# A change to a kernel

A Trainium2 kernel in raw Bass. Each change is traced through the code before it is run; then its result is given, and at the end why.

## The inputs

The reference program's inputs, by name, type and shape:

~~~text
L0_attn_hidden_states: float32 [1, 1024, 512]
L0_attn_Wq: float32 [4096, 512]
L0_attn_bq: float32 [4096]
L0_attn_Wk: float32 [1024, 512]
L0_attn_bk: float32 [1024]
L0_attn_Wv: float32 [1024, 512]
L0_attn_bv: float32 [1024]
L0_attn_Wo: float32 [512, 4096]
L0_attn_M: float32 [8, 128, 128]
L0_attn_z: float32 [8, 128]
L0_ffn_ln_w: float32 [512]
L0_ffn_gate_w: float32 [1792, 512]
L0_ffn_up_w: float32 [1792, 512]
L0_ffn_down_w: float32 [512, 1792]
L1_attn_Wqkv: float32 [512, 544]
L1_attn_Wo: float32 [512, 512]
L1_ffn_base_W: float32 [512, 512]
L1_ffn_gate_W: float32 [28, 512]
L1_ffn_lora_A: float32 [28, 8, 512]
L1_ffn_lora_B: float32 [28, 512, 8]
~~~

## The kernel

This version passes the check below. Parts that the changes do not touch are left out, as marked.

~~~python
from contextlib import ExitStack
import numpy as np
import concourse.bass as bass
from concourse import mybir
F32 = mybir.dt.float32
F32R = mybir.dt.float32r
BF16 = mybir.dt.bfloat16
U32 = mybir.dt.uint32
ALU = mybir.AluOpType
ACT = mybir.ActivationFunctionType
X = mybir.AxisListType.X
P = 128
S = 1024
HID = 512
NT = S // P
KC = HID // P
BANK = 512
LN_EPS = 1e-5
H0, D0, G0 = 8, 128, 4
DEN_EPS = 1e-6
INNER = 1792
NJ = INNER // P
RMS_EPS = 1e-5
HALF = 4
WCH = 2 * KC * P + HID
GW, UW, DW = 0, KC * P, 2 * KC * P
RAW_BUFS = 3
WBUFS = 3
WO_BUFS = 6
HEADS_AT = (0, 2, 5, 8)
FOLD_BANKS = (4, 5, 7, 4, 5, 7, 5, 7)
H1, D1 = 32, 16
PAIRS = H1 // 2
# ... lines 34 to 46 stand in the diff
NE, RANK, SCALING = 28, 8, 2.0
ER = NE * RANK
LG = NE + ER
PHASES = 4
def split12(v):
    v = np.asarray(v, np.float32)
    hi = ((v.view(np.uint32) + np.uint32(0x800)) & np.uint32(0xFFFFF000)).view(np.float32)
    return hi, (v - hi).astype(np.float32)
def constants():
    slopes = ((2.0 ** (-(2.0 ** -2.0))) ** np.arange(1, H1 + 1, dtype=np.float64)).astype(np.float32)
    s_hi, s_lo = split12(slopes)
    pos = np.arange(S, dtype=np.float32)
    a_hi, a_lo = split12(-(s_hi[None, :] * pos[:, None]))
    w0 = -(s_lo[None, :] * pos[:, None])
    b_hi, b_lo = split12(w0)
    one = np.ones((S, 1), np.float32)
    q_bias = np.stack([one * s_hi, a_hi, a_lo, one * s_lo, b_hi, b_lo], -1)
    q_rows = np.zeros((D1, 2, PAIRS, SPAN), np.float32)
    q_rows[:2 * BIAS_ROWS] = q_bias.reshape(2, SPAN, PAIRS, 2 * BIAS_ROWS).transpose(3, 0, 2, 1)
    k_bias = np.stack([pos, one[:, 0], one[:, 0], pos, one[:, 0], one[:, 0]], -1)
    k_rows = np.zeros((D1, 2, S), np.float32)
    for p in range(2):
# ... lines 69 to 75 stand in the diff
    c = np.arange(P)
    later = np.where(c[None, :] > c[:, None], np.float32(-1e30), np.float32(0))
    masks = np.stack([np.eye(P, dtype=np.float32), later, later.T])
    return {
        "c_ident": np.eye(P, dtype=np.float32),
        "c_masks": masks.transpose(1, 0, 2),
        "c_rows": rows,
        "c_krows": k_rows.reshape(2 * D1, 2, SPAN),
        "c_kpick": k_pick,
        "c_w0": w0,
        "c_iota": np.tile(np.arange(NE, dtype=np.float32), (P, 1)),
    }
def score_pieces(t):
    kw = (t + 1) * P
    out = []
    if kw <= BANK:
        n = BANK // kw
        for j in range(0, PAIRS, n):
            out += [(p, j, n, 0, kw, 0) for p in range(2)]
    else:
        rest = kw - BANK
        n = BANK // rest
        for j in range(0, PAIRS, n):
# ... lines 99 to 114 stand in the diff
    scores = len(slots)
    for e in range(2 * (NT + 3)):
        slots.append([None, None, None, None, None, e])
    for slot in slots:
# ... lines 119 to 125 stand in the diff
        even = max((due[t] - done) / (4 * (start[t] - LEAD) - n) for t in range(2, NT) if 4 * (start[t] - LEAD) > n)
        credit += even
        take = min(int(credit + 1e-6), len(left))
        credit -= take
        slots[n // 4][3][n % 4] = left[:take]
        left = left[take:]
        done += take
    for last in left:
        slots[start[NT - 1] - LEAD][3][0].append(last)
    enter, busy, at = [], set(), 0
    for t in range(NT):
        at = max(at, (t + 1) * (t + 2) - 1 + 2)
        enter.append(at)
        busy |= set(range(at, at + 6))
        at += 6
    halfway = enter[:NT - 1] + [start[NT - 1] + NT + 1]
    busy.add(halfway[NT - 1])
    turn3 = []
    for t in range(NT):
# ... lines 145 to 148 left out
        turn3.append(at)
    for t in range(NT):
        for q in range(2):
            slots[start[t] + (q + 1) * (t + 1)][4][3].append((t, f"copy{q}"))
# ... lines 153 to 163 left out
        for step, after, place in steps:
            slots[enter[t] + after][4][place].append((t, step))
        for step, after, place in steps3:
            slots[turn3[t] + after][4][place].append((t, step))
    assert turn3[NT - 1] + 1 < scores + 2 * (NT - 1)
    turned3_before = [[sum(at < e for at in turn3) for e in half] for half in (halfway, enter)]
    projected_before = [sum(e < at for e in enter) for at in turn3]
# ... lines 171 to 173 left out
def build(nc, A, out):
    ctx = ExitStack()
    with ctx:
# ... lines 177 to 216 left out
        def at(name, start, kb, shape, dt=F32):
            size = int(np.prod(shape[1:])) * mybir.dt.size(dt)
            assert start + int(kb * kib) + size <= b_at + room, (name, start + kb * kib + size - b_at - room)
# ... lines 220 to 254 left out
        qt = at("qt", c_at, 0, [P, PAIRS, S], F32R)
        kt = at("kt", c_at, 74, [STK, 2, S], F32R)
        kv = at("kv", c_at, 64, [P, SPAN])
        qh = at("qh", c_at, 82, [P, CHUNKS, SPAN], F32R)
        ql = at("ql", c_at, 118, [P, CHUNKS, SPAN], F32R)
        rows = at("rows", c_at, 110, [P, 2 * CHUNK_ROWS], F32R)
        k_rows = nt_hi[0:2 * D1].rearrange("r h k n -> r h (k n)")
        wo1_raw = at("wo1_raw", c_at, 66, [P, KC, HID])
# ... lines 263 to 287 left out
        id_in, bq_in, row_in, m_in, tab_in = map(sem, ("id_in", "bq_in", "row_in", "m_in", "tab_in"))
# ... lines 289 to 291 left out
        wkv_in, wo1_in, lb_in = sem("wkv_in"), sem("wo1_in"), sem("lb_in")
        wf_in, we_in = wq_in[0:RAW_BUFS], wq_in[RAW_BUFS:RAW_BUFS + 2]
        pre_var, pre_rstd, nx_ready, tr_done, nt_hi_ready, nt_ready = (
            sems(n, PHASES) for n in ("pre_var", "pre_rstd", "nx_ready", "tr_done", "nt_hi_ready", "nt_ready"))
# ... lines 296 to 309 left out
            sem, ("wkv_hi_ready", "wkv_ready", "wo1_hi_ready", "wo1_ready"))
        kv_done, kv_copied, k_hi_ready, k_ready, v_turned, v_ready, pads_ready = map(
            sem, ("kv_done", "kv_copied", "k_hi_ready", "k_ready", "v_turned", "v_ready", "pads_ready"))
        q_done, q_hi_ready, q_low_ready, rows_ready, qrow_in, kt_in = map(
            sem, ("q_done", "q_hi_ready", "q_low_ready", "rows_ready", "qrow_in", "kt_in"))
        q_in = sems("q_in", CHUNKS)
        s1_done, s1_read, shift_ready, shift_t_ready = map(sem, ("s1_done", "s1_read", "shift_ready", "shift_t_ready"))
        shift_in = sems("shift_in", 2)
        s2_done, p_ready, pv_done, o_read = map(sem, ("s2_done", "p_ready", "pv_done", "o_read"))
        bg_o, bg_o_read, bg_a, at_hi_ready, bg_a_read = map(sem, ("bg_o", "bg_o_read", "bg_a", "at_hi_ready", "bg_a_read"))
        we_hi_ready, we_ready, lb_hi_ready, lb_ready = map(sem, ("we_hi_ready", "we_ready", "lb_hi_ready", "lb_ready"))
        l3_done, gap_ready, gap_exp, hs_ready, ht_done, ht_hi_ready, ht_ready = map(
            sem, ("l3_done", "gap_ready", "gap_exp", "hs_ready", "ht_done", "ht_hi_ready", "ht_ready"))
        out_sem = sem("out_sem")
        slots, turned3_before, projected_before, normed_before = attention_slots()
# ... lines 325 to 337 stand in the diff
            return nh == 1 and k0 + kw == (t + 1) * P
        def s1_bank(use):
            return S1[use % S1_BUFS]
        def s2_bank(use):
            return S2[use % S2_BUFS] if use < last_use else S2_LAST[(use - last_use) % len(S2_LAST)]
        def wo0(h):
            b = h % WO_BUFS
            return wo0_raw[:, b] if b < 4 else wo0_more[b - 4][:]
        def wq_piece(w, i):
            return w[:, i % KC, i // KC * HID:(i // KC + 1) * HID]
        def cols(t):
            return slice(t * P, (t + 1) * P)
        def span(h):
            return slice(h * SPAN, (h + 1) * SPAN)
        def pairs(n):
            return slice(4 * (n % CHUNKS), 4 * (n % CHUNKS) + 4)
        def q_high_of(n):
            return qh[:, n] if n < CHUNKS else mt_hi[:, n % CHUNKS, span(0)]
        def q_low_of(n):
            return ql[:, n] if n < CHUNKS else mt_lo[:, n % CHUNKS, span(0)]
        def tile_transpose(p, t):
            if p in (1, 2):
                return mt_hi[:, :, cols(t)], mt_lo[:, :, cols(t)]
            if p == 3:
                return qt[:, 0:KC, cols(t)], qt[:, KC:2 * KC, cols(t)]
# ... lines 363 to 367 left out
        def f32(ap):
            return ap.bitcast(F32)
        block = ctx.enter_context(nc.Block())
        @block.sync
        def _(sp):
            def tile_in(t):
                sp.dma_start(x[:, t, :], A["x"][0, cols(t), :]).then_inc(x_in[t], 16)
            def wq_piece_in(i):
                sp.dma_start(wq_piece(wq_raw, i), wq_piece(A["wq"], i)).then_inc(wq_in[i], 16)
            def output_in(h):
                if h >= WO_BUFS:
                    sp.wait_ge(mw_done, h - WO_BUFS + 1)
                sp.dma_start(wo0(h), A["wo0"][h].rearrange("p (g n) -> p g n", g=G0)).then_inc(wo0_in[h % WO_BUFS], 16)
            tile_in(0)
            sp.dma_start(ident[:], A["c_ident"]).then_inc(id_in, 16)
            sp.dma_start(vec[:, 0:P + H0 * D0], A["bq"]).then_inc(bq_in, 16)
# ... lines 384 to 387 left out
            sp.dma_start(vec[:, P + H0 * D0:P + 2 * H0 * D0], A["z"]).then_inc(row_in, 16)
            sp.dma_start(vec[:, P + 2 * H0 * D0:], A["lnw"]).then_inc(row_in, 16)
            sp.dma_start(m_raw[:], A["m"]).then_inc(m_in, 16)
# ... lines 391 to 404 left out
            sp.dma_start(mask_raw[:], A["c_masks"]).then_inc(tab_in, 16)
            sp.dma_start(kpick[:], A["c_kpick"]).then_inc(tab_in, 16)
            sp.dma_start(w0[:], A["c_w0"]).then_inc(tab_in, 16)
            sp.dma_start(iota[:], A["c_iota"]).then_inc(tab_in, 16)
            for c in range(2 * NJ):
                if c == 0:
                    sp.wait_ge(mw_ready, H0)
                if c >= RAW_BUFS:
                    sp.wait_ge(wf_ready, c - RAW_BUFS + 1)
                sp.dma_start(wf_raw[:, c % RAW_BUFS, :], A["wf"][c % NJ]).then_inc(wf_in[c % RAW_BUFS], 16)
                if c == 4:
                    sp.wait_ge(y_done[0], NT)
                    sp.dma_start(wkv_raw[:], A["wkv"]).then_inc(wkv_in, 16)
                if c == 5:
                    sp.dma_start(f32(rows[:]), A["c_rows"]).then_inc(tab_in, 16)
# ... lines 420 to 452 stand in the diff
                        row = BIAS_AT + BIAS_ROWS * p + BIAS_ROWS - 2 + part
# ... lines 454 to 459 stand in the diff
                    for k in range(2):
                        sp.dma_start(we_raw[:, k, :], A["we"][k]).then_inc(we_in[k], 16)
                if t == 4:
                    sp.wait_ge(we_ready, 2)
                    for k in range(2):
                        sp.dma_start(we_raw[:, k, :], A["we"][k + 2]).then_inc(we_in[k], 16)
                    sp.dma_start(lb_raw[:], A["lb"][:, 0, :]).then_inc(lb_in, 16)
                if t == NT - 1:
                    sp.wait_ge(lb_ready, 1)
                    sp.dma_start(lb_raw[:], A["lb"][:, 1, :]).then_inc(lb_in, 16)
            for t in range(NT):
                sp.wait_ge(x_ready[3], t + 1)
                sp.dma_start(out[0, cols(t), :], x[:, t, :]).then_inc(out_sem, 16)
            sp.wait_ge(out_sem, 16 * NT)
        @block.vector
        def _(dve):
# ... lines 476 to 502 left out
            def pre_lo(p, t):
                hi, lo = tile_transpose(p, t)
                dve.wait_ge(nt_hi_ready[p], t + 1)
                dve.tensor_tensor(lo, TR[p].rearrange("p (k n) -> p k n", k=KC), f32(hi), ALU.subtract)\
                   .then_inc(nt_ready[p], 1)
# ... lines 508 to 559 left out
            for i in range(NT + 2):
# ... lines 561 to 568 left out
                first, last = (HEADS_AT[i], HEADS_AT[i + 1]) if i < 3 else (0, 0)
# ... lines 570 to 573 left out
                for h in range(first, min(first + 1, last)):
# ... lines 575 to 577 left out
                for h in range(first + 1, last):
# ... lines 579 to 613 left out
            def q_low(n):
                dve.wait_ge(q_hi_ready, n + 1)
                dve.scalar_tensor_tensor(q_low_of(n), QP[n % 2], SCALE, f32(q_high_of(n)), ALU.mult, ALU.subtract)\
                   .then_inc(q_low_ready, 1)
            def k_low(h):
                dve.wait_ge(k_hi_ready, h + 1)
                r = slice(HIGH2, HIGH2 + PD)
                for p in range(2):
                    ins = dve.scalar_tensor_tensor(kt[r, p, span(h)], KVP[h][r, :], kpick[r, p:p + 1],
                                                   f32(kt[r, p, span(h)]), ALU.mult, ALU.subtract)
                ins.then_inc(k_ready, 1)
            def row_maxima(t, n):
                b = t % 2
                use = s1_use[t, n]
                if n < len(pieces[t]):
                    q, j, nh, k0, kw, part = pieces[t][n]
# ... lines 630 to 636 left out
                    else:
                        dve.tensor_reduce(rowmax[:, b, part, q, j:j + nh],
                                          s1_bank(use)[:, 0:nh * kw].rearrange("p (h k) -> p h k", h=nh), X, ALU.max)\
# ... lines 640 to 656 left out
                    dve.tensor_copy(shift_t[:, b, :], s1_bank(use)[0:4 * PAIRS, 0:P]).then_inc(s1_read, 1)
                    dve.wait_ge(s1_read, use + 1)
                    dve.sem_inc(shift_t_ready, 1)
            def early_maxima(place):
                for item in early[place]:
                    row_maxima(*item)
            pre_stats(2, 4)
            pre_stats(2, 5)
            pre_norm(2, 4)
            q_low(0)
            pre_stats(2, 6)
            pre_norm(2, 5)
            pre_lo(2, 4)
            pre_stats(2, 7)
            pre_norm(2, 6)
            pre_lo(2, 5)
# ... lines 673 to 686 stand in the diff
                if step in ("norm0", "norm1"):
                    q = int(step == "norm1")
                    dve.wait_ge(bg_o, 2 * t + q + 1)
                    o = BG.rearrange("p (i g v) -> p i g v", i=4, g=4)
                    r = rsum[:, t % 2, q, :].rearrange("p (i g) -> p i g", i=4)
                    link(dve.reciprocal(r, o[:, :, :, D1]))
                    to = attn.rearrange("p (g i q d) -> p i g q d", g=4, i=4, q=2)[:, :, :, q, :]
                    dve.tensor_tensor(to, o[:, :, :, 0:D1], r.unsqueeze(3).broadcast_to([P, 4, 4, D1]), ALU.mult)\
                       .then_inc(bg_o_read, 1)
                elif step == "low":
                    dve.wait_ge(at_hi_ready, t + 1)
                    dve.tensor_tensor(at_lo, BG.rearrange("p (k n) -> p k n", k=KC), f32(at_hi), ALU.subtract)\
                       .then_inc(bg_a_read, 1)
                elif step == "stats":
                    post_stats(2, t, BG)
                elif step == "stats3":
# ... lines 703 to 744 left out
            for t, kb, p, after, steps_back, e in slots:
                for g in range(4):
                    for u, step in steps_back[g]:
                        back(u, step)
                    for item in after[g]:
                        row_maxima(*item)
# ... lines 751 to 755 left out
        def _(act):
# ... lines 757 to 803 left out
            for i in range(NT + 2):
                first, last = (HEADS_AT[i], HEADS_AT[i + 1]) if i < 3 else (0, 0)
                if 1 <= i <= NT:
                    act.wait_ge(den_ready, i)
                    for h in range(H0):
                        w = slice(h * D0, (h + 1) * D0)
# ... lines 810 to 820 left out
                for h in range(first, min(first + 1, last)):
# ... lines 822 to 827 left out
                for h in range(first + 1, last):
# ... lines 829 to 847 left out
                if c >= 2:
                    act.wait_ge(down_done, c - 1)
                split_hi(hid_hi[:, c % 2, :], hid[:, c % 2, :], hid_hi_ready)
                if c + 2 < 2 * NJ:
                    weight_hi(c + 2)
                if 0 <= c - NJ - 4 < HALF:
                    pre_hi(2, c - NJ - 4)
                if c == 3:
                    pre_hi(1, NT - 1)
                if 8 <= c < 8 + KC:
                    act.wait_ge(wkv_in, 16)
                    split_hi(wkv_hi[:, c - 8], wkv_raw[:, c - 8], wkv_hi_ready)
                if c == NJ:
                    for t in range(HALF):
                        post_apply(1, t, Y1[:, t, :])
# ... lines 863 to 877 stand in the diff
                    act.wait_ge(v_turned, h)
                act.activation(kv[:], KVP[h], ACT.Copy).then_inc(kv_copied, 1)
                for p in range(2):
                    r = slice(0, STK)
                    ins = act.activation(kt[r, p, span(h)], KVP[h][r, :], ACT.Copy, scale=kpick[r, p:p + 1])
                ins.then_inc(k_hi_ready, 1)
            def values_in(h):
                act.wait_ge(v_turned, h + 1)
                act.activation(vals[:, HALF * h:HALF * (h + 1), 0:D1],
                               VT.rearrange("p (t n) -> p t n", t=HALF)[:, :, BIAS_AT:BIAS_AT + D1], ACT.Copy)\
                   .then_inc(v_ready, 1)
            for t in range(HALF, NT):
                post_apply(1, t, Y1[:, t - HALF, :])
            act.wait_ge(tab_in, 96)
            act.wait_ge(pads_ready, 1)
            keys_values(0)
            q_high(0)
# ... lines 895 to 916 stand in the diff
                    act.wait_ge(pv_done, batch_base[t] + (q + 1) * (t + 1))
                    if t:
                        act.wait_ge(bg_o, 2 * (t - 1) + q + 1)
                    act.activation(o_sb[:, q], PV, ACT.Copy).then_inc(o_read, 1)
                elif step == "high":
                    act.wait_ge(bg_a, t + 1)
                    if t:
                        act.wait_ge(y_done[2], t)
                    split_hi(at_hi, BG.rearrange("p (k n) -> p k n", k=KC), at_hi_ready)
                elif step == "apply":
                    post_apply(2, t, BG)
                elif step == "high3":
                    pre_hi(3, t)
            def experts(e):
                i = e // 2
# ... lines 932 to 961 left out
        def _(pool):
# ... lines 963 to 990 left out
            pool.memset(vals[:, :, D1:D1 + 1], 1.0).then_inc(pads_ready, 1)
# ... lines 992 to 1002 left out
            for i in range(NT + 2):
# ... lines 1004 to 1009 left out
                if i == 3:
                    pool.wait_ge(tab_in, 64)
# ... lines 1012 to 1028 left out
            for c in range(2 * NJ):
# ... lines 1030 to 1045 left out
                if c == 9 + KC:
                    pool.wait_ge(tab_in, 96)
                    pool.tensor_copy(rows[:], f32(rows[:])).then_inc(rows_ready, 1)
                    pool.tensor_copy(k_rows, nx[0:2 * D1, 0]).then_inc(rows_ready, 1)
                if 0 <= c - NJ - 4 < HALF:
                    pre_scale(2, c - NJ - 4)
            post_scale(1, 4)
            post_scale(1, 5)
            add(1, 4)
            post_scale(1, 6)
            post_scale(1, 7)
            add(1, 5)
            pre_scale(2, 4)
            add(1, 6)
            pre_scale(2, 5)
            add(1, 7)
            pre_scale(2, 6)
            pre_scale(2, 7)
# ... lines 1064 to 1070 stand in the diff
            def expert_weights(k):
                pool.wait_ge(we_in[k % 2], 16 + 16 * (k // 2 + 1))
                pool.tensor_copy(we_hi[:, k, :], we_raw[:, k % 2, :]).then_inc(we_hi_ready, 1)
                pool.wait_ge(we_hi_ready, k + 1)
                pool.tensor_tensor(we_lo[:, k, :], we_raw[:, k % 2, :], f32(we_hi[:, k, :]), ALU.subtract)\
                    .then_inc(we_ready, 1)
            def adapter_weights(c):
                pool.wait_ge(lb_in, 16 * (c + 1))
                pool.tensor_copy(lb_hi[:, c, :], lb_raw[:]).then_inc(lb_hi_ready, 1)
                pool.wait_ge(lb_hi_ready, c + 1)
                pool.tensor_tensor(lb_lo[:, c, :], lb_raw[:], f32(lb_hi[:, c, :]), ALU.subtract).then_inc(lb_ready, 1)
            for t, kb, p, after, steps_back, e in slots:
                for g in range(5):
                    for u, step in steps_back[g]:
                        if step == "stats":
                            post_scale(2, u)
                        elif step == "apply":
# ... lines 1088 to 1094 stand in the diff
                                adapter_weights(0)
                        elif step == "stats3":
                            pre_scale(3, u)
                            if u == 6:
                                adapter_weights(1)
                if e is not None and e % 2 and e // 2 >= 3:
                    post_scale(3, e // 2 - 3)
                    add(3, e // 2 - 3)
        @block.tensor
        def _(pe):
            def product(dst, hi, lo, w_hi, w_lo, first, last):
                pe.matmul(dst, hi, w_hi, start=first, stop=False, skip_group_check=True)
                pe.matmul(dst, hi, w_lo, start=False, stop=False, skip_group_check=True)
                return pe.matmul(dst, lo, w_hi, start=False, stop=last, skip_group_check=True)
            def turn(dst, src):
                return pe.transpose(dst, src, ident[:])
            def pre_turn(p, t):
                pe.wait_ge(nx_ready[p], t + 1)
                if t:
                    pe.wait_ge(nt_ready[p], t)
# ... lines 1115 to 1119 left out
            def gate_up(c, part):
                b = c % WBUFS
                tok = slice(c // NJ * HALF * P, (c // NJ + 1) * HALF * P)
                pe.wait_ge(wf_ready, c + 1)
                if c % NJ == 0:
                    pe.wait_ge(nt_ready[1], HALF * (c // NJ + 1))
# ... lines 1126 to 1130 left out
                for k in range(KC):
                    w = slice(start + k * P, start + (k + 1) * P)
# ... lines 1133 to 1136 left out
            def spread(dst, start, n):
                for i in range(n):
                    w = slice(P + start + i * HID, P + start + (i + 1) * HID)
# ... lines 1140 to 1146 left out
            for i in range(NT + 2):
                if i < NT:
                    pe.wait_ge(nt_ready[0], i + 1)
                    if i:
                        pe.wait_ge(q0_ready, i)
                    for n in range(2):
                        for k in range(KC):
                            if i == 0:
                                pe.wait_ge(wq_ready, n * KC + k + 1)
                            w = slice(n * HID, (n + 1) * HID)
# ... lines 1157 to 1159 left out
                if i < 3:
                    if i == 0:
                        pe.wait_ge(m_in, 16)
                    for h in range(HEADS_AT[i], HEADS_AT[i + 1]):
# ... lines 1164 to 1171 left out
                        if h == 0:
# ... lines 1173 to 1175 left out
                            pe.wait_ge(nt_ready[0], 2)
# ... lines 1177 to 1203 left out
            def down(c):
                b, j = c % WBUFS, c % NJ
                pe.wait_ge(hid_ready, c + 1)
                w = slice(DW, DW + HID)
# ... lines 1208 to 1221 left out
                    gate_up(c, 0)
                    gate_up(c, 1)
                if 0 <= c - NJ - 4 < HALF:
                    pre_turn(2, c - NJ - 4)
                if c == 1:
                    pe.wait_ge(delta_ready[0], NT)
                if c:
                    down(c - 1)
                if c == 3:
                    pre_turn(1, NT - 1)
            down(2 * NJ - 1)
            def s1_item(t, n):
                use = s1_use[t, n]
                dst = s1_bank(use)
                if use >= S1_BUFS:
                    pe.wait_ge(s1_read, use - S1_BUFS + 1)
# ... lines 1238 to 1245 stand in the diff
                      .then_inc(s1_done, 1)
                    return
                q, j, nh, k0, kw, part = pieces[t][n]
                diagonal = k0 + kw == (t + 1) * P and not masked_on_dve(t, n)
                for i in range(nh):
                    ins = pe.matmul(dst[:, i * kw:(i + 1) * kw], qt[0:STK, j + i, cols(t)], kt[:, q, k0:k0 + kw],
                                    start=(i == 0), stop=not diagonal, skip_group_check=True)
                if diagonal:
                    ins = pe.matmul(dst[:, 0:nh * kw].rearrange("p (h k) -> p h k", h=nh)[:, :, kw - P:kw],
                                    masks[:, 0, :], masks[:, 1, :].unsqueeze(1).broadcast_to([P, nh, P]),
                                    start=False, stop=True, skip_group_check=True)
                ins.then_inc(s1_done, 1)
            def project(h, k, dst, w):
                pe.matmul(dst, wkv_hi[:, k, w], mt_hi[:, k, span(h)], start=(k == 0), stop=False)
                pe.matmul(dst, wkv_hi[:, k, w], mt_lo[:, k, span(h)], start=False, stop=False)
                return pe.matmul(dst, wkv_lo[:, k, w], mt_hi[:, k, span(h)], start=False, stop=(k == KC - 1))
            def queries(n, ks):
                if ks[0] == 0 and n >= 2:
                    pe.wait_ge(q_low_ready, n - 1)
                f = n % CHUNKS
                for k in ks:
                    ins = project(n // CHUNKS, k, QP[n % 2], slice(f * P, (f + 1) * P))
                if ks[-1] == KC - 1:
                    ins.then_inc(q_done, 1)
            def keys(h):
                for k in range(KC):
                    ins = project(h, k, KVP[h], slice(HID, QKV))
                ins.then_inc(kv_done, 1)
            def turn_values(h):
                pe.wait_ge(kv_copied, h + 1)
                if h:
                    pe.wait_ge(v_ready, h)
                for t in range(HALF):
                    ins = turn(VT[:, t * P:(t + 1) * P], kv[:, t * P:(t + 1) * P])
                ins.then_inc(v_turned, 1)
            def early_items(place):
# ... lines 1282 to 1288 stand in the diff
            pe.wait_ge(nt_ready[2], HALF)
            keys(0)
            queries(0, whole)
            pe.wait_ge(delta_ready[1], NT)
            turn_values(0)
            queries(1, first_half)
            pre_turn(2, 4)
            queries(1, second_half)
            queries(2, first_half)
# ... lines 1298 to 1313 stand in the diff
                early_items(f)
            def s2_piece(use, t, kb, p, g):
                dst = s2_bank(use)
                if use < last_use + S2_BUFS:
                    if use >= S2_BUFS:
                        pe.wait_ge(p_ready, use - S2_BUFS + 1)
                elif use < last_use + len(S2_LAST):
                    pe.wait_ge(s1_read, len(s1_order))
                else:
                    pe.wait_ge(p_ready, use - len(S2_LAST) + 1)
                diagonal = kb == t
                ins = pe.matmul(dst, kt[:, p, cols(kb)], qt[0:STK, 4 * g:4 * g + 4, cols(t)],
                                start=True, stop=not diagonal, skip_group_check=True)
                if diagonal:
                    ins = pe.matmul(dst, masks[:, 0, :], masks[:, 2, :].unsqueeze(1).broadcast_to([P, 4, P]),
                                    start=False, stop=True, skip_group_check=True)
                ins.then_inc(s2_done, 1)
            def values(batch, t, kb, p):
                pe.wait_ge(p_ready, 4 * batch + 4)
                if kb == 0 and t + p:
                    pe.wait_ge(o_read, 2 * t + p)
                for g in range(4):
                    ins = pe.matmul(PV[VW * g:VW * (g + 1), :], vals[:, kb, :],
                                    probs[:, (4 * batch + g) % P_BUFS, :], start=(kb == 0), stop=(kb == t),
                                    skip_group_check=True)
                ins.then_inc(pv_done, 1)
            def back(t, step):
                if step in ("turn0", "turn1"):
                    q = int(step == "turn1")
# ... lines 1343 to 1348 stand in the diff
                        pe.wait_ge(bg_o_read, 2 * t + 1)
                    for i in range(4):
                        ins = turn(BG[:, i * P:(i + 1) * P], o_sb[:, q, i * P:(i + 1) * P])
                    ins.then_inc(bg_o, 1)
                elif step == "turn2":
                    pe.wait_ge(bg_o_read, 2 * t + 2)
                    for k in range(KC):
                        ins = turn(BG[:, k * P:(k + 1) * P], attn[:, k * P:(k + 1) * P])
                    ins.then_inc(bg_a, 1)
                elif step[:-1] == "project":
                    k = int(step[-1])
                    if k == 0:
                        pe.wait_ge(bg_a_read, t + 1)
                        if t == 0:
                            pe.wait_ge(wo1_ready, 1)
                    ins = product(BG, at_hi[:, k], at_lo[:, k], wo1_hi[:, k], wo1_lo[:, k], k == 0, k == KC - 1)
# ... lines 1365 to 1370 left out
            def experts(e):
                i = e // 2
                if e % 2 == 0 and i < NT:
                    pe.wait_ge(nt_ready[3], i + 1)
# ... lines 1375 to 1386 left out
                        product(O3[i % 4], hi[:, k], lo[:, k], we_hi[:, k, 0:HID], we_lo[:, k, 0:HID], k == 0, False)
                if e % 2 and 2 <= i < NT + 2:
                    t = i - 2
                    pe.wait_ge(ht_ready, t + 1)
                    if t == 0:
                        pe.wait_ge(lb_ready, 2)
                    for c in range(2):
                        ins = product(O3[t % 4], ht_hi[:, t % 2, c], ht_lo[:, t % 2, c], lb_hi[:, c], lb_lo[:, c],
                                      False, c == 1)
                    ins.then_inc(y_done[3], 1)
                if e % 2 and 1 <= i <= NT:
                    t = i - 1
                    pe.wait_ge(hs_ready, t + 1)
                    if t:
                        pe.wait_ge(ht_ready, t)
# ... lines 1402 to 1408 stand in the diff
            before = None
            for t, kb, p, after, steps_back, e in slots:
                if kb == 0 and p == 0:
                    pe.wait_ge(shift_in[t % 2], 64 * (t // 2 + 1))
                for g in range(4):
                    if g == 3 and before is not None:
                        values(*before)
                    for u, step in steps_back[g]:
                        back(u, step)
                    if t is not None:
                        s2_piece(4 * batch + g, t, kb, p, g)
                    for item in after[g]:
                        s1_item(*item)
                before = (batch, t, kb, p) if t is not None else None
                batch += t is not None
                for u, step in steps_back[4]:
# ... lines 1425 to 1427 left out
def layouts(i):
    def hidden_major(w):
        return w.T.reshape(KC, P, w.shape[0]).transpose(1, 0, 2)
    heads = i["L0_attn_Wq"].reshape(H0, G0, D0, HID)[:, 0].reshape(H0 * D0, HID)
    gate, up = (i[f"L0_ffn_{n}_w"].reshape(NJ, P, KC, P).transpose(0, 3, 2, 1).reshape(NJ, P, KC * P)
                for n in ("gate", "up"))
    down = i["L0_ffn_down_w"].T.reshape(NJ, P, HID)
    wqkv = i["L1_attn_Wqkv"].reshape(KC, P, HID + 2 * D1)
    q_cols = wqkv[:, :, :HID].reshape(KC, P, CHUNKS, 4, PD).transpose(0, 1, 2, 4, 3).reshape(KC, P, HID)
    k_cols, v_cols = wqkv[:, :, HID:HID + D1], wqkv[:, :, HID + D1:]
    experts = np.concatenate([i["L1_ffn_base_W"], i["L1_ffn_gate_W"], i["L1_ffn_lora_A"].reshape(ER, HID)])
    return {
        "x": i["L0_attn_hidden_states"],
        "wq": hidden_major(heads),
        "bq": np.concatenate([np.ones((1, P), np.float32), i["L0_attn_bq"].reshape(H0, G0, D0)[:, 0].reshape(1, H0 * D0)],
                             axis=1),
        "z": i["L0_attn_z"].reshape(1, H0 * D0),
        "m": i["L0_attn_M"].transpose(2, 0, 1),
# ... lines 1446 to 1452 stand in the diff
    }
def kernel(**inputs):
    import concourse.bacc as _bacc
    from concourse.bass_utils import run_bass_kernel_spmd as _run
    nc = _bacc.Bacc("TRN2", target_bir_lowering=False, num_devices=1)
    arrays, aps = {}, {}
    for name, a in {**layouts({n: np.asarray(v) for n, v in inputs.items()}), **constants()}.items():
        a = np.ascontiguousarray(a)
        arrays[f"in_{name}"] = a
        aps[name] = nc.dram_tensor(f"in_{name}", a.shape, mybir.dt.from_np(a.dtype), kind="ExternalInput").ap()
    out = nc.dram_tensor("out_0", (1, S, HID), F32, kind="ExternalOutput").ap()
    build(nc, aps, out)
    r = _run(nc, [arrays], core_ids=[0])
    return r.results[0]["out_0"]
~~~

## The check

Each version is built for the chip and then run in the instruction-level simulator with its race detector on. The run must end, and the outputs must be finite and agree with the reference within bounds. A version can fail by a data race, a semaphore race, a deadlock, NaN or inf, wrong values, a read of memory that it has not written, or a refusal by the build. The simulator fills memory that was never written with NaN and refuses most reads of bytes that still belong to an earlier tile.

## Change 1, to the kernel above

~~~diff
--- before.py
+++ after.py
@@ -34,13 +34,12 @@
 SCALE = float(D1) ** -0.5
 BIAS_ROWS = 6
 PD = 2 * D1
-BIAS_AT, LOW_A, HIGH2, LOW_B = 32, 48, 64, 96
-STK = LOW_B + D1
+LOW, HIGH2, BIAS_AT = 32, 64, 96
+STK = BIAS_AT + D1
 SPAN = S // 2
 CHUNKS = HID // P
 CHUNK_ROWS = PAIRS * SPAN * D1 // P
 QKV = HID + P
-EARLY_SHARES = (6, 6, 6, 8)
 VW = 32
 S1_BUFS, S2_BUFS, P_BUFS = 3, 3, 12
 LEAD, DELAY = 3, 3
@@ -69,7 +68,7 @@
         k_rows[BIAS_ROWS * p:BIAS_ROWS * (p + 1), p, :] = k_bias.T
     rows = np.concatenate([q_rows[:, h].reshape(P, -1) for h in range(2)], axis=1)
     k_pick = np.zeros((P, 2), np.float32)
-    for p, starts in enumerate(((0, LOW_A, HIGH2), (D1, HIGH2 + D1, LOW_B))):
+    for p, starts in enumerate(((0, LOW, HIGH2), (D1, LOW + D1, HIGH2 + D1))):
         for start in starts:
             k_pick[start:start + D1, p] = 1
     w0 = w0.reshape(NT, P, PAIRS, 2).transpose(1, 0, 3, 2)
@@ -99,16 +98,17 @@
             out += [(p, j + i, 1, 0, BANK, 0) for i in range(n) for p in range(2)]
             out += [(p, j, n, BANK, rest, 1) for p in range(2)]
     return out
+def early_maxima_order():
+    first = [(0, n) for n in range(len(score_pieces(0)) + 1)]
+    second = [(1, n) for n in range(len(score_pieces(1)))]
+    return [first[0:4] + second[0:2], first[4:6] + second[2:6], first[6:8] + second[6:10] + first[8:],
+            second[10:]]
 def row_maxima_order():
-    order = []
-    for t in range(NT):
+    order = sum(early_maxima_order(), [])
+    for t in range(2, NT):
         items = [(t, n) for n in range(len(score_pieces(t)))]
-        if t == 1 or t >= 3:
-            order += items[:DELAY] + [(t - 1, len(score_pieces(t - 1)))] + items[DELAY:]
-        else:
-            order += items
-        if t in (1, NT - 1):
-            order.append((t, len(items)))
+        order += items[:DELAY] + [(t - 1, len(score_pieces(t - 1)))] + items[DELAY:]
+    order.append((NT - 1, len(score_pieces(NT - 1))))
     return order
 def attention_slots():
     slots = [[t, kb, p, None, None, None] for t in range(NT) for p in range(2) for kb in range(t + 1)]
@@ -119,7 +119,7 @@
         slot[3] = [[] for g in range(4)]
         slot[4] = [[] for g in range(5)]
     start = [t * (t + 1) for t in range(NT)]
-    left = [item for item in row_maxima_order() if item[0] >= 2]
+    left = row_maxima_order()[len(sum(early_maxima_order(), [])):]
     due = [left.index((t, len(score_pieces(t)))) + 1 if t >= 2 else 0 for t in range(NT)]
     done, credit = 0, 0.0
     for n in range(4 * (start[NT - 1] - LEAD)):
@@ -325,13 +325,8 @@
         pieces = [score_pieces(t) for t in range(NT)]
         s1_order = row_maxima_order()
         s1_use = {item: use for use, item in enumerate(s1_order)}
-        s1_first = s1_use[2, 0]
         batch_base = [t * (t + 1) for t in range(NT)]
-        early, first = [], 0
-        for share in EARLY_SHARES:
-            early.append(s1_order[first:first + share])
-            first += share
-        assert first == s1_first
+        early = early_maxima_order()
         last_use = 4 * batch_base[NT - 1]
         def masked_on_dve(t, n):
             q, j, nh, k0, kw, part = pieces[t][n]
@@ -420,33 +415,27 @@
                     sp.dma_start(nx[0:2 * D1, 0], A["c_krows"]).then_inc(tab_in, 16)
             sp.wait_ge(down_done, 2 * NJ)
             sp.wait_ge(rows_ready, 2)
-            sp.dma_start(f32(qt[BIAS_AT:BIAS_AT + D1, :, span(0)]), f32(rows[:, 0:CHUNK_ROWS])).then_inc(qrow_in, 16)
-            def high_in(n):
-                sp.wait_ge(q_hi_ready, n + 1)
-                if n >= CHUNKS:
-                    sp.wait_ge(q_in[n % CHUNKS], 64)
-                sp.dma_start(f32(qt[0:PD, pairs(n), span(n // CHUNKS)]), f32(q_high_of(n))).then_inc(q_in[n % CHUNKS], 16)
-            def low_a_in(n):
-                sp.wait_ge(q_low_ready, n + 1)
-                sp.dma_start(f32(qt[LOW_A:LOW_A + D1, pairs(n), span(n // CHUNKS)]), f32(q_low_of(n)[0:P // 2]))\
-                  .then_inc(q_in[n % CHUNKS], 16)
+            sp.dma_start(wo1_raw[:], A["wo1"]).then_inc(wo1_in, 16)
+            def bias_rows_in(h):
+                if h:
+                    sp.wait_ge(qrow_in, 16 * h)
+                sp.dma_start(f32(qt[BIAS_AT:BIAS_AT + D1, :, span(h)]),
+                             f32(rows[:, h * CHUNK_ROWS:(h + 1) * CHUNK_ROWS])).then_inc(qrow_in, 16)
             def key_rows_in(h):
                 sp.wait_ge(k_hi_ready, h + 1)
+                if h:
+                    sp.wait_ge(kt_in, 16 * h)
                 sp.dma_start(f32(kt[BIAS_AT:BIAS_AT + D1, :, span(h)]), f32(k_rows[:, h, :])).then_inc(kt_in, 16)
-            key_rows_in(0)
-            high_in(0)
-            for n in range(1, 2 * CHUNKS):
-                high_in(n)
-                low_a_in(n - 1)
-                if n == CHUNKS:
-                    sp.wait_ge(kt_in, 16)
-                    key_rows_in(1)
-                    sp.wait_ge(qrow_in, 16)
-                    sp.dma_start(f32(qt[BIAS_AT:BIAS_AT + D1, :, span(1)]), f32(rows[:, CHUNK_ROWS:2 * CHUNK_ROWS]))\
-                      .then_inc(qrow_in, 16)
-            low_a_in(2 * CHUNKS - 1)
-            sp.dma_start(wo1_raw[:], A["wo1"]).then_inc(wo1_in, 16)
-            for t in range(NT):
+            def queries_in(n):
+                f, rest = n % CHUNKS, (pairs(n), span(n // CHUNKS))
+                if n >= CHUNKS:
+                    sp.wait_ge(q_in[f], 48)
+                sp.wait_ge(q_hi_ready, n + 1)
+                sp.dma_start(f32(qt[(slice(0, PD), *rest)]), f32(q_high_of(n))).then_inc(q_in[f], 16)
+                sp.dma_start(f32(qt[(slice(HIGH2, HIGH2 + PD), *rest)]), f32(q_high_of(n))).then_inc(q_in[f], 16)
+                sp.wait_ge(q_low_ready, n + 1)
+                sp.dma_start(f32(qt[(slice(LOW, LOW + PD), *rest)]), f32(q_low_of(n))).then_inc(q_in[f], 16)
+            def shift_rows_in(t):
                 sp.wait_ge(shift_t_ready, t + 1)
                 for p in range(2):
                     for part in range(2):
@@ -454,6 +443,18 @@
                         src = (2 * p + part) * PAIRS
                         sp.dma_start(f32(qt[row:row + 1, :, cols(t)]), f32(shift_t[src:src + PAIRS, t % 2, :]))\
                           .then_inc(shift_in[t % 2], 16)
+            bias_rows_in(0)
+            key_rows_in(0)
+            for n in range(CHUNKS):
+                queries_in(n)
+            bias_rows_in(1)
+            key_rows_in(1)
+            shift_rows_in(0)
+            shift_rows_in(1)
+            for n in range(CHUNKS, 2 * CHUNKS):
+                queries_in(n)
+            for t in range(2, NT):
+                shift_rows_in(t)
                 if t == 2:
                     sp.wait_ge(wo1_ready, 1)
                     sp.wait_ge(v_turned, 2)
@@ -673,14 +674,14 @@
             pre_norm(2, 7)
             q_low(1)
             pre_lo(2, 6)
+            dve.wait_ge(tab_in, 96)
+            k_low(0)
             q_low(2)
             pre_lo(2, 7)
-            dve.wait_ge(tab_in, 96)
-            k_low(0)
             q_low(3)
             for f in range(CHUNKS):
                 q_low(CHUNKS + f)
-                if f == CHUNKS - 1:
+                if f == 1:
                     k_low(1)
                 early_maxima(f)
             def back(t, step):
@@ -863,15 +864,6 @@
             def q_high(n):
                 act.wait_ge(q_done, n + 1)
                 split_hi(q_high_of(n), QP[n % 2], q_hi_ready, SCALE)
-                act.wait_ge(q_hi_ready, n + 1)
-                if n >= CHUNKS:
-                    act.wait_ge(q_in[n % CHUNKS], 64)
-                act.dma_start(f32(qt[HIGH2:HIGH2 + PD, pairs(n), span(n // CHUNKS)]), f32(q_high_of(n)))\
-                   .then_inc(q_in[n % CHUNKS], 16)
-            def low_b_in(n):
-                act.wait_ge(q_low_ready, n + 1)
-                act.dma_start(f32(qt[LOW_B:LOW_B + D1, pairs(n), span(n // CHUNKS)]), f32(q_low_of(n)[P // 2:P]))\
-                   .then_inc(q_in[n % CHUNKS], 16)
             def keys_values(h):
                 act.wait_ge(kv_done, h + 1)
                 if h:
@@ -895,22 +887,17 @@
             pre_hi(2, 4)
             values_in(0)
             q_high(1)
-            low_b_in(0)
             pre_hi(2, 5)
             q_high(2)
-            low_b_in(1)
             pre_hi(2, 6)
-            low_b_in(2)
             pre_hi(2, 7)
             q_high(3)
             keys_values(1)
-            low_b_in(3)
             q_high(4)
             values_in(1)
             for n in range(CHUNKS + 1, 2 * CHUNKS):
                 q_high(n)
-                low_b_in(n - 1)
-            low_b_in(2 * CHUNKS - 1)
+            act.wait_ge(qrow_in, 32)
             def back(t, step):
                 if step in ("copy0", "copy1"):
                     q = int(step == "copy1")
@@ -1064,7 +1051,7 @@
             pool.wait_ge(wo1_in, 16)
             pool.wait_ge(q_done, 2 * CHUNKS)
             for f in range(CHUNKS):
-                pool.wait_ge(q_in[f], 64)
+                pool.wait_ge(q_in[f], 48)
             pool.tensor_copy(wo1_hi[:], wo1_raw[:]).then_inc(wo1_hi_ready, 1)
             pool.wait_ge(wo1_hi_ready, 1)
             pool.tensor_tensor(wo1_lo[:], wo1_raw[:], f32(wo1_hi[:]), ALU.subtract).then_inc(wo1_ready, 1)
@@ -1088,7 +1075,7 @@
                             add(2, u)
                             if u == 1:
                                 for f in range(CHUNKS):
-                                    pool.wait_ge(q_in[f], 128)
+                                    pool.wait_ge(q_in[f], 96)
                             if u in (1, 2, 4, 5):
                                 expert_weights((1, 2, 4, 5).index(u))
                             if u == 5:
@@ -1238,8 +1225,9 @@
                 if (t, n) == (HALF, 0):
                     pe.wait_ge(qrow_in, 32)
                     pe.wait_ge(kt_in, 32)
+                    pe.wait_ge(k_ready, 2)
                     for f in range(CHUNKS):
-                        pe.wait_ge(q_in[f], 128)
+                        pe.wait_ge(q_in[f], 96)
                 if n == len(pieces[t]):
                     pe.wait_ge(shift_ready, t + 1)
                     pe.transpose(dst[0:4 * PAIRS, 0:P], shift[:, t % 2].rearrange("p q s j -> p (q s j)"), ident[:])\
@@ -1282,7 +1270,7 @@
                 for t, n in early[place]:
                     if n < len(pieces[t]):
                         q, j, nh, k0, kw, part = pieces[t][n]
-                        pe.wait_ge(q_in[(j + nh - 1) // 4], 64)
+                        pe.wait_ge(q_in[(j + nh - 1) // 4], 48)
                     s1_item(t, n)
             first_half, second_half, whole = range(KC // 2), range(KC // 2, KC), range(KC)
             pe.wait_ge(wkv_ready, KC)
@@ -1298,16 +1286,17 @@
             pre_turn(2, 5)
             queries(2, second_half)
             pre_turn(2, 6)
-            queries(3, whole)
+            queries(3, first_half)
             pre_turn(2, 7)
+            queries(3, second_half)
+            pe.wait_ge(nt_ready[2], NT)
+            keys(1)
+            queries(4, whole)
+            turn_values(1)
             pe.wait_ge(mask_ready, 1)
             pe.wait_ge(kt_in, 16)
             pe.wait_ge(qrow_in, 16)
             pe.wait_ge(k_ready, 1)
-            pe.wait_ge(nt_ready[2], NT)
-            keys(1)
-            queries(4, whole)
-            turn_values(1)
             early_items(0)
             for f in range(1, CHUNKS):
                 queries(CHUNKS + f, whole)
@@ -1343,6 +1332,8 @@
                     pe.wait_ge(o_read, 2 * t + q + 1)
                     if q == 0 and t:
                         pe.wait_ge(delta_ready[2], t)
+                    if q == 0 and t == 0:
+                        pe.wait_ge(k_ready, 2)
                     if turned3_before[q][t]:
                         pe.wait_ge(nt_ready[3], turned3_before[q][t])
                     if q == 1:
@@ -1402,7 +1393,6 @@
                     for c in range(2):
                         ins = turn(HT[0:ER // 2, c * P:(c + 1) * P], hs[:, t % 2, c * (ER // 2):(c + 1) * (ER // 2)])
                     ins.then_inc(ht_done, 1)
-            pe.wait_ge(k_ready, 2)
             pe.wait_ge(v_ready, 2)
             pe.wait_ge(q_low_ready, 2 * CHUNKS)
             batch = 0
@@ -1446,7 +1436,7 @@
         "wo0": i["L0_attn_Wo"].reshape(HID, H0, G0, D0).transpose(1, 3, 2, 0).reshape(H0, D0, G0 * HID),
         "lnw": i["L0_ffn_ln_w"].reshape(1, HID),
         "wf": np.concatenate([gate, up, down], axis=2),
-        "wkv": np.concatenate([q_cols] + 2 * [k_cols] + [v_cols] + 5 * [k_cols], axis=2).transpose(1, 0, 2),
+        "wkv": np.concatenate([q_cols] + 6 * [k_cols] + [v_cols] + [k_cols], axis=2).transpose(1, 0, 2),
         "wo1": i["L1_attn_Wo"].reshape(KC, P, HID).transpose(1, 0, 2),
         "we": experts.T.reshape(KC, P, HID + LG),
         "lb": i["L1_ffn_lora_B"].transpose(0, 2, 1).reshape(2, ER // 2, HID).transpose(1, 0, 2),
~~~

### Trace

1. Diff in order.
 - Constants: rows become LOW 32, HIGH2 64, BIAS_AT 96, with STK 112. EARLY_SHARES goes.
 - `k_pick` starts: (0,32,64) and (16,48,80).
 - `early_maxima_order`, `row_maxima_order`, `left`: the s1 order, hence `s1_use` and the S1 bank ring.
 - Build: `early` comes from the function; `s1_first` is gone.
 - SP: `wo1_raw` load earlier; three DMAs per query chunk (`q_in` 48/96); shift rows 0 and 1 before chunks 4..7.
 - DVE: `k_low(0)` before `q_low(2)`; `k_low(1)` at f==1.
 - ACT: its DMAs and `q_in`/`q_low_ready` waits are removed; `qrow_in` 32 is added.
 - Pool and PE: 64/128 become 48/96; PE waits move; `queries(3)` is split.
 - `wkv`: columns become 6 K, V, K.

2. Row layout. K sits at projection rows 0..95 and 112..127, V at 96..111; 6+1+1 blocks of 16 fill the P in QKV. `values_in` reads VT columns BIAS_AT..BIAS_AT+D1 = 96..111, which is V. ACT writes kt[0:112] scaled by `kpick`: for p=0 rows 0..15, 32..47, 64..79 hold K high; for p=1 rows 16..31, 48..63, 80..95. Rows 96..111 become zero, then `key_rows_in` fills them after `k_hi_ready`. `k_low` rewrites 64..95 with the low part. Facing them in qt are high 0..31, low 32..63, high 64..95, bias 96..111. The products are qhi·khi, qlo·khi, qhi·klo and bias: the values are right.

3. Operands. `k_low` starts at partition 64 in kt, KVP and kpick alike, 32 partitions, one PSUM input. The low DMA moves [128,512] to [32,4,512], the same count and order as the high one (partition = d*4 + pair, from `q_cols`). Legal and consistent.

4. s1 order. `score_pieces(0)` has 8 items (4 j values, 2 q), `score_pieces(1)` has 16. `first` has 9, `second` 16. The places hold 6, 6, 4-5=2+4+1=7, and 6: 25 items. Coverage: first 0:4, 4:6, 6:8, 8:; second 0:2, 2:6, 6:10, 10:. Nothing is lost or doubled. (1,16) now follows (2,0),(2,1),(2,2). PE and DVE use the same lists, so the ring S1[use % 3] keeps matching. `rowmax` is indexed by t % 2: t=0 and t=1 interleave in different halves, and t=2 begins after (0,8). The lines of the shift computation itself are left out.

5. Does (1,16) come in time? In `left` it has index 3. due[2] = 3+1+29+3+1 = 37 over 4*(6-3)=12 places gives 3.08, so three items at n=0 and three at n=1: slot 0, g=1. PE wants `shift_in[1]` at slot start[1]=2, later in its stream. For t=3 the rate is 70/36, smaller. In time.

6. Can SP block the others? It sits at `shift_rows_in(1)` until `shift_t_ready` 2, which needs PE to enter the slots. PE needs `v_ready` 2, `q_low_ready` 8 and `shift_in[0]` 64. `q_low(7)` needs `q_hi_ready` 8; ACT no longer waits on `q_in`, so no SP work for n≥4 is required. `shift_rows_in(0)` needs (0,8), place 2, whose pieces want `q_in[0..3]` ≥ 48, issued before. ACT's `qrow_in` 32 comes from `bias_rows_in(1)`, also issued before. The first consumer of 96, (4,0), lies at index 66 of `left`, well after (1,16); Pool's wait is at u==1. No cycle.

7. Prologue on three engines. PE `pre_turn(2,6)` needs `nt_ready` 6, from `pre_lo(2,5)`. `queries(3, first_half)` needs `q_low_ready` 2, from `q_low(1)`, which follows `pre_lo(2,5)`. `pre_turn(2,7)` needs `pre_lo(2,6)`; ACT `pre_hi(2,6)` precedes it. `pre_lo(2,7)` follows `k_low(0)` and `q_low(2)`, which want `keys_values(0)` and `q_high(2)`, both earlier on ACT. Then `keys(1)`, `keys_values(1)`, `queries(4)` (`q_low_ready` 3), `turn_values(1)` (`kv_copied` 2, `v_ready` 1). It closes.

8. PSUM: PE used to wait `k_ready` 1 before `keys(1)`; could `keys(1)` overwrite KVP[0] under `k_low(0)` if the banks alias? `keys(1)` waits `nt_ready[2]` ≥ 8, given by `pre_lo(2,7)`, now behind `k_low(0)` on DVE. The Trainium skill (VectorE/ScalarE queues) calls that queue strict FIFO. VT is a separate bank, or `turn_values(0)`, which waits only for `kv_copied`, could not have been right before.

9. The `k_ready` 2 wait before the slots is removed. `k_low(1)` at f==1 precedes `q_low(7)` at f==3 in DVE's queue, and PE still waits `q_low_ready` 8 before any s2, PV or BG write. BG has its own wait at t==0, and kt span 1 is read only from (4,0), which waits `k_ready` 2. Early S1 writes overlapped `k_low(1)` before, at f==3, so those banks are apart.

10. Semaphores. `q_in[f]`: three DMAs give 48; the next three come only after SP's `wait_ge(q_in[f], 48)`, so 48 and 96 each mean exactly one set. `qrow_in` and `kt_in` likewise wait for 16 before the second DMA. The Trainium skill (DMA) requires the full count; every wait uses it.

11. Removed ACT waits: `q_in` 64 also told ACT that qh and ql were read. Could an ACT write in the slots hit them? Its exps follow `s2_done`; PE passed `q_in` ≥ 48 for f 0..3 in the early items. `rows` is covered by the added `qrow_in` 32. Pool guards wo1 with 48. Chunks 4..7 stage in mt span 0, written after `q_done` 5, so behind all span 0 reads by queries 0..3 and keys(0); Pool and PE wait 96.

12. Shift rows against bias rows: `shift_rows_in(0)` overwrites bytes of `bias_rows_in(0)`. `shift_t_ready` follows s1 matmuls issued after `qrow_in` 16, and for t≥4 after 32. The s1 reads of those columns are finished by then. Ordered.

13. `wo1_raw`, c_at+66..74 KiB, is now loaded right after `down_done` 56 and `rows_ready` 2. In print its neighbours are kv 64..66, kt 74..82, qt 0..64: disjoint. The placements of the earlier phase are left out, so an old tenant still read by Pool or ACT cannot be excluded. A hidden use of `s1_first` likewise; its only printed use was the assert.

14. Weighing. No fault follows from the printed lines. The riskiest new access is the `wo1_raw` DMA, closed only as far as `sp.wait_ge(down_done, 2 * NJ)` and `rows_ready` reach; next is `keys(1)` without `k_ready`, closed by `pe.wait_ge(nt_ready[2], NT)`. The forecast is a pass; a failure would most likely be a data race in an overlay.

Verdict before the run: it passes the check (chance of passing: 78 in 100).

### Result

The version passed the check. It also gave the right result on a Trainium2 chip.

## Why change 1 passed

A near version failed with a data race:

~~~text
RaceCondition: Single-core race (core 0)
WRITE(probs_93) without proper synchronization with prior op READ(rows_89) that updates qrow_in to 32, but this WRITE only waited on qrow_in >= 16. The prior op is SDMA packets on HWDGE queue of SP (qSPDynamicHW) engines 0,1,2,3,4,5,6,7,8,9,10,11,12,13,14,15 (#91 on engine 0).
Prior Instruction I-243 :  SP DMACopy wait:S[qrow_in]>=16 out=[dt.float32@qt_84_set+1573376:[[16384, 16], [1024, 16], [1, 512]]] in=[dt.float32@rows_89_set+1024:[[2048, 128], [512, 2], [1, 512]]] queue=qSPDynamicHW mode=Copy oob_is_err=True cce_op=AluOpType.bypass single_packet=False ant_dge_precooked=False  update:S[qrow_in]+=16
[cut]
~~~

From that version to this one:

~~~diff
--- before.py
+++ after.py
@@ -448,10 +448,9 @@
             for n in range(CHUNKS):
                 queries_in(n)
+            bias_rows_in(1)
             key_rows_in(1)
-            queries_in(CHUNKS)
             shift_rows_in(0)
             shift_rows_in(1)
-            bias_rows_in(1)
-            for n in range(CHUNKS + 1, 2 * CHUNKS):
+            for n in range(CHUNKS, 2 * CHUNKS):
                 queries_in(n)
             for t in range(2, NT):
@@ -899,4 +898,5 @@
             for n in range(CHUNKS + 1, 2 * CHUNKS):
                 q_high(n)
+            act.wait_ge(qrow_in, 32)
             def back(t, step):
                 if step in ("copy0", "copy1"):
~~~

The easiest place to break is the memory that `probs` shares with `rows`. `bias_rows_in(1)` reads the second half of `rows` into `qt`, and the exponentials later write `probs` over those bytes. The placement of `probs` is not printed; the near version's message shows the overlap.

There the DMA, I-243, reads `rows` from offset 1024 (`CHUNK_ROWS`) after waiting for `qrow_in` 16, and raises the semaphore to 32. The `probs` write was ordered only behind 16. The kept message does not name the writing engine; it is likely ACT. In that version `bias_rows_in(1)` stood behind both early shift-row calls, and ACT had no wait for 32.

Here `act.wait_ge(qrow_in, 32)` stands after ACT's last `q_high` and before the slot work. `bias_rows_in(h)` waits for 16 before its second DMA, so 32 means both reads are complete. The Trainium skill's DMA page gives the rule: only the full increment says that a DMA has landed, and a place on the same queue is no substitute for that wait.

The wait cannot hang. `bias_rows_in(1)` is issued before `shift_rows_in(0)`, and of the SP work ahead of it the printed needs are `down_done` and `rows_ready` from the earlier phase, then chunks 0 to 3 and `k_hi_ready` 1, which ACT and DVE supply before that point. What protected these bytes in the kernel before the change is not in the printed lines.

The trace in hindsight. The decisive line is in step 11, "`rows` is covered by the added `qrow_in` 32". It names the right bytes and wait but not `probs` as the new tenant; step 6 shows why the wait is met. Step 14 ranks the `wo1_raw` load and `keys(1)` as riskiest and leaves this overlay out.

Step 6: "(0,8), place 2, whose pieces want `q_in[0..3]` ≥ 48". Place 2's own pieces want `q_in[1]`, `q_in[2]` and `q_in[3]`; `q_in[0]` is wanted in place 0. The conclusion stands.

Step 13 gives the wait as `down_done` 56. `NJ` is 1792 // 128 = 14, so `2 * NJ` is 28. The ordering it describes is unchanged.

Steps 8 and 9 inferred separate banks from the passing code, and step 13 left the old tenants under `wo1_raw` open, since those placements are left out. The clean run found no race there; the correct chip result is one good run, not proof of order.

To carry over. When a DMA that reads a staging buffer is moved, or waits are removed from an engine, find what later overwrites that buffer and check that its writer is ordered behind the completion of the last read, as by its own or another engine's wait for the full completion count, and that this DMA is issued before anything that needs the writer.
